# A change to a kernel

A Trainium2 kernel in Tile. Each change is traced through the code before it is run; then its result is given, and at the end why.

## The inputs

The reference program's inputs, by name, type and shape:

~~~text
x: float32 [4096, 256]
adj: int32 [4096, 4096]
L0_gnn_W: float32 [256, 256]
L0_gnn_b_W: float32 [256]
L0_gnn_a_vec: float32 [512]
L0_gnn_b_a: float32 [1]
L1_gnn_W: float32 [256, 256]
L1_gnn_a: float32 [512, 1]
L2_gnn_W: float32 [4, 256, 64]
L2_gnn_a: float32 [4, 128]
L3_gnn_W: float32 [256, 256]
L3_gnn_a: float32 [512, 1]
L3_gnn_wtrans: float32 [512, 256]
~~~

## The kernel

This version passes the check below. Parts that the changes do not touch are left out, as marked.

~~~python
from contextlib import ExitStack
import concourse.bass as bass
import concourse.tile as tile
from concourse import mybir
from concourse.masks import make_identity
from concourse._compat import with_exitstack
F32 = mybir.dt.float32
F16 = mybir.dt.float16
BF16 = mybir.dt.bfloat16
U8 = mybir.dt.uint8
I32 = mybir.dt.int32
AF = mybir.ActivationFunctionType
ALU = mybir.AluOpType
AX = mybir.AxisListType
PSUM = bass.MemoryType.PSUM
P = 128
N = 4096
D = 256
NT = N // P
IB = 512
NIB = N // IB
IT = IB // P
CH = 4
NCH = NT // CH
SLOPE = 0.2
EPS = 1e-5
HEADS, DH = 4, 64
@with_exitstack
def dense_layers(ctx: ExitStack, tc: tile.TileContext, a: dict, out: bass.AP):
    nc = tc.nc
    const = ctx.enter_context(tc.tile_pool(name="const", bufs=1))
    gpool = ctx.enter_context(tc.tile_pool(name="g", bufs=1))
    wpool = ctx.enter_context(tc.tile_pool(name="w", bufs=2))
    prep = ctx.enter_context(tc.tile_pool(name="prep", bufs=1))
    mpool = ctx.enter_context(tc.tile_pool(name="mask", bufs=10))
    work = ctx.enter_context(tc.tile_pool(name="work", bufs=6))
    rows = ctx.enter_context(tc.tile_pool(name="rows", bufs=2))
    small = ctx.enter_context(tc.tile_pool(name="small", bufs=2))
    dram = ctx.enter_context(tc.tile_pool(name="dram", bufs=1, space=bass.MemoryType.DRAM))
    ps_acc = ctx.enter_context(tc.tile_pool(name="ps_acc", bufs=5, space=PSUM))
    ps_tp = ctx.enter_context(tc.tile_pool(name="ps_tp", bufs=1, space=PSUM))
    ps_mm = ctx.enter_context(tc.tile_pool(name="ps_mm", bufs=2, space=PSUM))
    ident = const.tile([P, P], F32, name="ident")
    make_identity(nc, ident)
    ones = const.tile([P, P], F32, name="ones")
    nc.gpsimd.memset(ones, 1.0)
    neghalf = const.tile([P, IT], F32, name="neghalf")
    nc.gpsimd.memset(neghalf, -0.5)
    mask_d = [dram.tile([P, NT, IB], U8, name=f"mask_d{ib}", tag=f"mask_d{ib}") for ib in range(NIB)]
    x_d = [
        [dram.tile([IB, D], F32, name=f"x{l}_d{ib}", tag=f"x{l}_d{ib}") for ib in range(NIB)]
        for l in range(3)
    ]
    def block_rows(ap):
        return ap.rearrange("(c p) d -> p c d", p=P)
    def x_rows(l, ib):
        if l == 0:
            return block_rows(a["x"][ib * IB : (ib + 1) * IB, :])
        return block_rows(x_d[l - 1][ib])
    def load_mask(l, ib, c, stage):
        m = mpool.tile([P, CH, IB], U8, name=f"m_{l}_{ib}_{c}", tag="m")
# ... lines 62 to 64 left out
        raw = stage.tile([P, CH, IB], I32, name=f"raw_{ib}_{c}", tag="raw")
# ... lines 66 to 71 left out
        nc.vector.tensor_scalar(m, raw, 0.0, None, op0=ALU.is_gt)
# ... lines 73 to 76 left out
    def weights(l):
        L = Layer()
        L.l = l
        L.heads = (1, 1, HEADS, 2)[l]
        ncols = (D + 2, D + 2, D + 2 * HEADS, 2 * D + 4)[l]
        L.w = wpool.tile([P, 2, ncols], F32, name=f"w{l}", tag="w")
        L.bias = None
        if l == 2:
# ... lines 85 to 89 left out
            wt = prep.tile([DH, HEADS, D], F32, name="wt2", tag="wt")
            nc.sync.dma_start(wt, a["L2_WT"].rearrange("h o i -> o h i"))
            av = prep.tile([DH, HEADS, 2], F32, name="av2", tag="av")
            nc.sync.dma_start(av, a["L2_av"])
            ps = ps_mm.tile([P, 2, 2 * HEADS], F32, name="wa2", tag="mm")
# ... lines 95 to 117 left out
        wt = prep.tile([P, 2, D], F32, name=f"wt{l}", tag="wt")
        nc.sync.dma_start(wt, a[srcT].rearrange("(c p) i -> p c i", p=P))
        av = prep.tile([P, 2, 2], F32, name=f"av{l}", tag="av")
        nc.sync.dma_start(av, a[f"L{l}_av"])
        ps = ps_mm.tile([P, 2, 2], F32, name=f"wa{l}", tag="mm")
# ... lines 123 to 139 left out
        if l == 0:
            L.bias = prep.tile([1, D + 2], F32, name="bias0", tag="bias")
            nc.sync.dma_start(L.bias[:, 0:D], a["L0_bW_row"])
            ba = prep.tile([1, 1], F32, name="ba0", tag="ba")
            nc.sync.dma_start(ba, a["L0_ba"])
            bc = prep.tile([P, 2], F32, name="bc0", tag="bc")
            nc.sync.dma_start(bc, a["L0_bW_col"])
            pb = ps_mm.tile([1, 2], F32, name="pb0", tag="mm")
# ... lines 148 to 154 left out
    def node_tiles(L, gc_pool):
        l, H = L.l, L.heads
        tags = (("ga",), ("gb",), ("ga",), ("gb", "gc"))[l]
        L.g = []
        for tag in tags:
            g = (gc_pool if tag == "gc" else gpool).tile(
                [P, NT, D + 1 if tag == "gc" else D + HEADS], F32, name=f"g{l}_{tag}", tag=tag
            )
            L.g.append(g)
        L.st = small.tile([P, NT, 2 * H], F32, name=f"st{l}", tag="st")
        L.c = small.tile([P, NT, H], F32, name=f"c{l}", tag="c")
        L.hs = small.tile([P, 2, NT], F32, name=f"hs{l}", tag="hs")
    def project(L, ib, xb):
        l, H = L.l, L.heads
        mv = small.tile([P, IT, 2], F32, name=f"mv_{l}_{ib}", tag="mv")
        for it in range(IT):
            st6 = small.tile([P, 6], F32, name=f"st6_{l}_{ib}_{it}", tag="st6")
            nc.vector.bn_stats(st6, xb[:, it, :])
            nc.vector.bn_aggr(mv[:, it, :], st6)
        rstd = small.tile([P, IT], F32, name=f"rstd_{l}_{ib}", tag="rstd")
        nc.vector.tensor_scalar(rstd, mv[:, :, 1], EPS, None, op0=ALU.add)
        nc.gpsimd.tensor_tensor(rstd, rstd, neghalf, op=ALU.pow)
        for it in range(IT):
            jt = ib * IT + it
            z = rows.tile([P, D], F32, name=f"z_{l}_{jt}", tag="z")
            nc.vector.tensor_scalar(
                z, xb[:, it, :], mv[:, it, 0:1], rstd[:, it : it + 1], op0=ALU.subtract, op1=ALU.mult
            )
            nc.vector.scalar_tensor_tensor(z, z, 0.0, z, op0=ALU.is_gt, op1=ALU.mult)
            tp = ps_tp.tile([P, 2, P], F32, name=f"hTp_{l}_{jt}", tag="tp")
            for c in range(2):
                nc.tensor.transpose(tp[:, c, :], z[:, c * P : (c + 1) * P], ident)
            hT = rows.tile([P, 2, P], F32, name=f"hT_{l}_{jt}", tag="hT")
            for c in range(2):
                nc.scalar.activation(
                    hT[:, c, :], tp[:, c, :], AF.Identity, accum_out=L.hs[:, c, jt : jt + 1]
                )
            for k in range(2 if l == 3 else 1):
                n = D if k else D + 2 * H
                ps = ps_mm.tile([P, n], F32, name=f"pj_{l}_{jt}_{k}", tag="mm")
                for c in range(2):
                    nc.tensor.matmul(
                        ps,
                        lhsT=hT[:, c, :],
                        rhs=L.w[:, c, k * (D + 4) : k * (D + 4) + n],
                        start=(c == 0),
                        stop=(c == 1 and L.bias is None),
                    )
                if L.bias is not None:
                    nc.tensor.matmul(ps, lhsT=ones[0:1, :], rhs=L.bias, start=False, stop=True)
                g = L.g[k]
                if k == 0:
                    nc.scalar.copy(L.st[:, jt, :], ps[:, D : D + 2 * H])
                    nc.scalar.activation(L.c[:, jt, :], L.st[:, jt, H : 2 * H], AF.Exp, scale=SLOPE - 1.0)
                if l == 2:
                    nc.scalar.activation(g[:, jt, D : D + H], ps[:, D + H : D + 2 * H], AF.Exp)
                    for h in range(H):
                        cols = slice(h * DH, (h + 1) * DH)
                        nc.scalar.activation(
                            g[:, jt, cols], ps[:, cols], AF.Copy, scale=g[:, jt, D + h : D + h + 1]
                        )
                else:
                    nc.scalar.activation(g[:, jt, D : D + 1], L.st[:, jt, H + k : H + k + 1], AF.Exp)
                    nc.scalar.activation(
                        g[:, jt, 0:D], ps[:, 0:D], AF.Copy, scale=g[:, jt, D : D + 1]
                    )
    def column_sums(L):
        L.sums = []
        hs = small.tile([P, 2, 1], F32, name=f"hsum_{L.l}", tag="hsum", bufs=1)
        nc.vector.tensor_reduce(hs, L.hs, AX.X, ALU.add)
        for k in range(len(L.g)):
            ps = ps_mm.tile([P, D], F32, name=f"cs_{L.l}_{k}", tag="mm")
# ... lines 227 to 234 left out
            s = small.tile([P, D + 1], F32, name=f"sum_{L.l}_{k}", tag=f"sum{k}", bufs=1)
            nc.scalar.copy(s[:, 0:D], ps)
            nc.gpsimd.memset(s[:, D : D + 1], float(N))
            if L.bias is not None:
                pb = ps_mm.tile([P, D], F32, name=f"csb_{L.l}", tag="mm")
# ... lines 240 to 244 left out
    def target_rows(L, ib):
        grow = rows.tile([P, L.heads, IB], F32, name=f"grow_{L.l}_{ib}", tag="grow")
        for h in range(L.heads):
            ps = ps_mm.tile([P, IT, P], F32, name=f"sT_{L.l}_{ib}_{h}", tag="mm")
            for it in range(IT):
                jt = ib * IT + it
                nc.tensor.transpose(
                    ps[:, it, :], L.st[:, jt, h : h + 1].to_broadcast([P, P]), ident
                )
            nc.scalar.activation(
                grow[:, h, :], ps.rearrange("p a b -> p (a b)"), AF.Exp, scale=1.0 - SLOPE
            )
        return grow
    def weight(L, jt, h, grow, m):
        p = work.tile([P, IB], F32, name=f"p_{L.l}_{h}_{jt}", tag="p")
        op = ALU.min if L.l == 3 and h == 1 else ALU.max
        nc.vector.scalar_tensor_tensor(
            p, grow[:, h, :], L.c[:, jt, h : h + 1], m[:, jt % CH, :], op0=op, op1=ALU.mult
        )
        return p
    def attend(L, ib, h, grow, masks):
        accs = [
            ps_acc.tile([P, D + 1], F32, name=f"acc_{L.l}_{ib}_{h}_{it}", tag="acc")
# ... lines 268 to 280 left out
    def attend_heads(L, ib, grow, masks):
        accs = [
            ps_acc.tile([P, IB], F32, name=f"acc_{L.l}_{ib}_{k}", tag="acc") for k in range(3)
# ... lines 284 to 303 left out
    def elu_add(dst, y, x, name):
        n = rows.tile([P, D], F32, name=f"n_{name}", tag="elu_n", bufs=1)
        nc.vector.tensor_scalar(n, y, 0.0, None, op0=ALU.min)
        e = rows.tile([P, D], F32, name=f"ee_{name}", tag="elu_e", bufs=1)
        nc.scalar.activation(e, n, AF.Exp)
        nc.vector.tensor_sub(y, y, n)
        nc.vector.tensor_add(y, y, x)
        nc.vector.scalar_tensor_tensor(dst, e, -1.0, y, op0=ALU.add, op1=ALU.add)
    def heads_end(L, ib, accs, xb, xn):
        o = rows.tile([P, 3, IB], F32, name=f"o_{ib}", tag="o", bufs=1)
        for k in range(3):
            nc.scalar.copy(o[:, k, :], accs[k])
        for it in range(IT):
            tp = ps_tp.tile([P, 3, P], F32, name=f"oT_{ib}_{it}", tag="tp")
            for k in range(3):
                nc.tensor.transpose(tp[:, k, :], o[:, k, it * P : (it + 1) * P], ident)
            rz = small.tile([P, HEADS], F32, name=f"rz_{ib}_{it}", tag="rz4")
# ... lines 321 to 331 left out
    def attend_end(L, ib, h, accs, xb, xn):
        u = f"{L.l}_{ib}_{h}"
        for it in range(IT):
            acc = accs[it]
            y = rows.tile([P, D + 1], F32, name=f"y_{u}_{it}", tag="y")
            empty = small.tile([P, 1], F32, name=f"empty_{u}_{it}", tag="empty")
            nc.vector.tensor_scalar(empty, acc[:, D : D + 1], 0.0, None, op0=ALU.is_equal)
            nc.vector.scalar_tensor_tensor(y, L.sums[h], empty, acc, op0=ALU.mult, op1=ALU.add)
            rz = small.tile([P, 1], F32, name=f"rz_{u}_{it}", tag="rz")
# ... lines 341 to 354 left out
    def run_layer(L, nxt, stage):
# ... lines 356 to 358 left out
        for ib in range(NIB):
            xb = rows.tile([P, IT, D], F32, name=f"xb_{l}_{ib}", tag="xb")
            nc.sync.dma_start(xb, x_rows(l, ib))
            xn = rows.tile([P, IT, D], F32, name=f"xn_{l}_{ib}", tag="xn", bufs=1)
# ... lines 363 to 370 left out
            nc.gpsimd.dma_start(block_rows(dst), xn)
            if nxt is not None:
                project(nxt, ib, xn)
    def next_layer(l, gc_pool=None):
        L = weights(l)
        node_tiles(L, gc_pool)
        return L
    L0 = next_layer(0)
    for ib in range(NIB):
        xb = rows.tile([P, IT, D], F32, name=f"xb_in_{ib}", tag="xb")
        nc.sync.dma_start(xb, x_rows(0, ib))
        project(L0, ib, xb)
    with tc.tile_pool(name="stage", bufs=2) as stage:
# ... lines 384 to 387 left out
    with tc.tile_pool(name="gc", bufs=1) as gc_pool:
# ... lines 389 to 391 left out
DP = CH
JT = NT - DP
TS0 = IT
DENSE = (4, 2, 1, 1)
ORDER = (None, (0, 4, 1, 5, 2, 6, 3, 7), (0, 4, 5, 6, 7, 2, 1, 3), (0, 2, 3, 4, 5, 6, 7, 1))
LISTED0 = 48
GR = 4
GP = P // GR
QUADS = (0,) * IT + (2,) * IT + (1,) * (NT - 2 * IT)
SHARED = (0,) * IT + (4, 3, 2, 2, 5, 5, 4, 4, 4, 4, 4, 3, 3, 3, 3, 3, 2, 3, 2, 2, 2, 2, 2, 2, 2, 2, 2, 1)
CAPS = tuple(GR * q + s for q, s in zip(QUADS, SHARED))
MAXCAP = max(CAPS)
OFFS = [sum(QUADS[:T]) + sum(SHARED[:T]) for T in range(NT + 1)]
NLIST = OFFS[NT]
BASE = 1 << 14
HALF = N // 2
LH = (1, 1, HEADS, 2)
PART = (D + 2, D + 2, DH + 2, D + 2)
GW = tuple(h * p for h, p in zip(LH, PART))
MW = IB // 4
MASKS_IN = {1: (2, False), 2: (1, False), 3: (1, True)}
FRONT = tuple(MW * ((l, False) in MASKS_IN.values()) for l in range(4))
TW = tuple(FRONT[l] + GW[l] + MW * ((l, True) in MASKS_IN.values()) for l in range(4))
LEAD = (0, 2, 3, 6)
RUN = 2
OWN0 = 7
HW = MW // 2
TURNS = (4, 5, 6, 1, 7, 2, 3)
@with_exitstack
def list_layers(ctx: ExitStack, tc: tile.TileContext, a: dict, out: bass.AP, flag):
    nc = tc.nc
    const = ctx.enter_context(tc.tile_pool(name="s_const", bufs=1))
    keep = ctx.enter_context(tc.tile_pool(name="s_keep", bufs=1))
    work = ctx.enter_context(tc.tile_pool(name="s_work", bufs=7))
    rows = ctx.enter_context(tc.tile_pool(name="s_rows", bufs=2))
    small = ctx.enter_context(tc.tile_pool(name="s_small", bufs=4))
    dram = ctx.enter_context(tc.tile_pool(name="s_dram", bufs=1, space=bass.MemoryType.DRAM))
    ps_acc = ctx.enter_context(tc.tile_pool(name="s_acc", bufs=6, space=PSUM))
    ps_mm = ctx.enter_context(tc.tile_pool(name="s_mm", bufs=2, space=PSUM))
    ident = const.tile([P, P], F32, name="s_ident")
    make_identity(nc, ident)
    ones = const.tile([P, P], F32, name="s_ones")
    nc.gpsimd.memset(ones, 1.0)
    eps = const.tile([P, 1], F32, name="s_eps")
    nc.gpsimd.memset(eps, EPS)
    minus = const.tile([P, 1], F32, name="s_minus")
    nc.gpsimd.memset(minus, -1.0)
    nc.scalar.preload_act_table_set("natural_log_exp_and_others")
    onesb = const.tile([P, P], F16, name="s_onesb")
    nc.gpsimd.memset(onesb, 1.0)
    tri = const.tile([P, P], F16, name="s_tri")
# ... lines 443 to 448 left out
    places = const.tile([P, NT - TS0], F32, name="places")
    for T in range(TS0, NT):
        nc.gpsimd.memset(places[:, T - TS0 : T - TS0 + 1], float(2 * BASE + P * SHARED[T]))
    pause = const.tile([P, 256], F32, name="pause")
    gathers = [0]
    def gather(dst, src, index_ap, offset):
        nc.gpsimd.indirect_dma_start(
            out=dst,
            out_offset=None,
            in_=src,
            in_offset=bass.IndirectOffsetOnAxis(ap=index_ap, axis=0),
            element_offset=offset,
        )
        gathers[0] += 1
        if gathers[0] % RUN == 0:
            nc.gpsimd.memset(pause, 0.0)
    x = keep.tile([P, NT, D], F32, name="x")
    mpre = keep.tile([P, DP, N], U8, name="mpre")
    mlist = keep.tile([P, NLIST, P], U8, name="mlist")
    den0 = keep.tile([P, NT], F32, name="den0")
    over = keep.tile([P, NT - TS0], F32, name="over")
    table = [dram.tile([N + 1, TW[l]], F32, name=f"table{l}", tag=f"table{l}") for l in range(4)]
    mask_t = {
        b: dram.tile([N + 1, IB], U8, name=f"mask_t{b}", tag=f"mask_t{b}")
        for b in range(NIB)
        if b not in MASKS_IN and b != OWN0
    }
    table_own = dram.tile([N + 1, HW + GW[0] + HW], F32, name="table_own", tag="table_own")
    def table_rows(t, jt):
        r0 = jt // CH * CH * P
        r0 += 1 if r0 >= HALF else 0
        return t[r0 : r0 + CH * P, :].rearrange("(p k) d -> p k d", k=CH)
    def feature_rows(l, jt):
        return table_rows(table[l], jt)[:, :, FRONT[l] : FRONT[l] + GW[l]]
    def mask_rows(b, jt):
        if b not in MASKS_IN:
            return table_rows(mask_t[b], jt)
        l, behind = MASKS_IN[b]
        c0 = FRONT[l] + GW[l] if behind else 0
        return table_rows(table[l], jt)[:, :, c0 : c0 + MW].bitcast(U8)
# ... lines 489 to 491 left out
    def weights(l, pool, prep, q):
        L = layers[l] = Layer()
        L.l = l
        L.H, L.part = LH[l], PART[l]
        ncols = D + 3 * L.H + (D if l == 3 else 0)
        L.w = pool.tile([P, 2, ncols], F32, name=f"s_w{l}", tag=f"s_w{l}")
        L.s = small.tile([P, NT, L.H], F32, name=f"s_s{l}", tag=f"s_s{l % 2}", bufs=1)
        L.ready = [False] * NT
        L.bias = None
        L.table = table[l]
        L.made = False
        L.making = make_weights(L, pool, prep, q)
        return L
    def make_weights(L, pool, prep, q):
        l = L.l
        if l == 2:
# ... lines 508 to 512 left out
            wt = prep.tile([DH, HEADS, D], F32, name="s_wt2", tag="wt")
            q.dma_start(wt, a["L2_WT"].rearrange("h o i -> o h i"))
            av = prep.tile([DH, HEADS, 2], F32, name="s_av2", tag="av")
            q.dma_start(av, a["L2_av"])
            yield 15.0
            ps = ps_mm.tile([P, 2, 2 * HEADS], F32, name="s_wa2", tag="mm")
# ... lines 519 to 547 left out
        wt = prep.tile([P, 2, D], F32, name=f"s_wt{l}", tag="wt")
        q.dma_start(wt, a[srcT].rearrange("(c p) i -> p c i", p=P))
        av = prep.tile([P, 2, 2], F32, name=f"s_av{l}", tag="av")
        q.dma_start(av, a[f"L{l}_av"])
        if l == 0:
            L.bias = prep.tile([1, D + 2], F32, name="s_bias0", tag="s_bias")
            q.dma_start(L.bias[:, 0:D], a["L0_bW_row"])
            ba = prep.tile([1, 1], F32, name="s_ba0", tag="ba")
            q.dma_start(ba, a["L0_ba"])
            bc = prep.tile([P, 2], F32, name="s_bc0", tag="bc")
            q.dma_start(bc, a["L0_bW_col"])
        yield 15.0
        ps = ps_mm.tile([P, 2, 2], F32, name=f"s_wa{l}", tag="mm")
# ... lines 561 to 576 left out
        if l == 0:
            pb = ps_mm.tile([1, 2], F32, name="s_pb0", tag="mm")
# ... lines 579 to 584 left out
            pb = ps_mm.tile([P, D + 2], F32, name="s_pbb", tag="mm")
            nc.tensor.matmul(pb, lhsT=ones[0:1, :], rhs=L.bias, start=True, stop=True)
            L.bias = const.tile([P, D + 3], F32, name="s_bias_all")
# ... lines 588 to 591 left out
        L.made = True
    posts, lists_q = [], []
    clock = [0.0]
    def push(queue, work, delay=0.0):
        queue.append([work, clock[0] + delay])
    def pump(queue, n, width=1, force=False):
        k = 0
        while n and k < min(width, len(queue)):
            if queue[k][1] > clock[0] and not force:
                k += 1
                continue
            n -= 1
            try:
                queue[k][1] = clock[0] + (next(queue[k][0]) or 0.0)
            except StopIteration:
                queue.pop(k)
    def ensure(done):
        while not done():
            assert posts
            pump(posts, 1, force=True)
    stored = [-1] * NT
    def node_rows(L, T0):
        u = f"{L.l}_{T0}"
        tiles = (T0, T0 + 1)
        while any(stored[T] < L.l - 1 for T in tiles) or not L.made:
            yield
        mv = small.tile([P, 2, 2], F32, name=f"s_mv_{u}", tag="mv")
        for k, T in enumerate(tiles):
            st6 = small.tile([P, 6], F32, name=f"s_st6_{u}_{k}", tag="st6")
            nc.vector.bn_stats(st6, x[:, T, :])
            nc.vector.bn_aggr(mv[:, k, :], st6)
            yield
        r = small.tile([P, 3, 2], F32, name=f"s_r_{u}", tag="r")
        nc.scalar.activation(r[:, 0], mv[:, :, 1], AF.Ln, bias=eps)
        nc.scalar.activation(r[:, 0], r[:, 0], AF.Exp, scale=-0.5)
        zs = []
        for k, T in enumerate(tiles):
            z = rows.tile([P, D], F32, name=f"s_z_{u}_{k}", tag="z", bufs=4)
            (nc.gpsimd if L.l == 0 else nc.vector).tensor_scalar(z, x[:, T, :], mv[:, k, 0:1], 0.0, op0=ALU.subtract, op1=ALU.max)
            zs.append(z)
        if L.bias is not None:
            for T in tiles:
                nc.gpsimd.tensor_add(x[:, T, :], x[:, T, :], L.bias[:, 0:D])
        yield 1.5
        nc.vector.scalar_tensor_tensor(r[:, 1], mv[:, :, 1], EPS, r[:, 0], op0=ALU.add, op1=ALU.mult)
        nc.vector.scalar_tensor_tensor(r[:, 1], r[:, 1], -0.5, r[:, 0], op0=ALU.mult, op1=ALU.mult)
        nc.vector.scalar_tensor_tensor(r[:, 2], r[:, 1], 1.5, r[:, 0], op0=ALU.add, op1=ALU.mult)
        hTs = []
        for k, T in enumerate(tiles):
            tp = ps_mm.tile([P, 2, P], F32, name=f"s_tp_{u}_{k}", tag="mm")
            for c in range(2):
                nc.tensor.transpose(tp[:, c, :], zs[k][:, c * P : (c + 1) * P], ident)
            hT = rows.tile([P, 2, P], F32, name=f"s_hT_{u}_{k}", tag="hT")
            nc.scalar.copy(hT, tp)
            hTs.append(hT)
            yield
        yield 1.5
        for k, T in enumerate(tiles):
            g = L.rows(T)
            yield from project(L, T, g, hTs[k], r[:, 2, k : k + 1])
            L.ready[T] = True
            if L.l == 0 and T % CH == CH - 1:
                nc.sync.dma_start(feature_rows(L.l, T), L.g[:, T - CH + 1 : T + 1, :])
            elif L.l > 0:
                nc.sync.dma_start(feature_rows(L.l, T)[:, T % CH, :], g)
    def rows_of(L, pool):
        def f(T):
            if T < DP:
                return L.pre[:, T, :]
            return pool.tile([P, GW[L.l]], F32, name=f"s_g_{L.l}_{T}", tag="gout", bufs=3)
        return f
    def project(L, T, g, hT, r):
        l, H, n = L.l, L.H, L.part
        u = f"{l}_{T}"
        re = small.tile([P, H], F32, name=f"s_re_{u}", tag=f"re{H}")
        parts = g.rearrange("p (h n) -> p h n", h=H)
        for k in range(2 if l == 3 else 1):
            cols = D if k else D + 3 * H
            ps = ps_mm.tile([P, cols], F32, name=f"s_pj_{u}_{k}", tag="mm")
            for c in range(2):
                nc.tensor.matmul(
                    ps,
                    lhsT=hT[:, c, :],
                    rhs=L.w[:, c, k * (D + 6) : k * (D + 6) + cols],
                    start=(c == 0),
                    stop=(c == 1),
                )
            if k == 0:
                t = ps[:, D + H : D + 3 * H]
                if L.bias is not None:
                    for i in range(2):
                        nc.scalar.activation(
                            g[:, D + i : D + i + 1],
                            t[:, i : i + 1],
                            AF.Exp,
                            scale=r,
                            bias=L.bias[:, D + 1 + i : D + 2 + i],
                        )
                    nc.scalar.activation(
                        L.s[:, T, :], ps[:, D : D + H], AF.Identity, scale=r, bias=L.bias[:, D : D + 1]
                    )
                else:
                    nc.scalar.activation(
                        parts[:, :, n - 2 : n], t.rearrange("p (h k) -> p h k", h=H), AF.Exp, scale=r
                    )
                    nc.scalar.activation(L.s[:, T, :], ps[:, D : D + H], AF.Copy, scale=r)
                nc.scalar.activation(re, parts[:, :, n - 2], AF.Copy, scale=r)
            if l == 2:
                nc.vector.tensor_tensor(
                    parts[:, :, 0:DH],
                    ps[:, 0:D].rearrange("p (h o) -> p h o", h=H),
                    re.unsqueeze(2).to_broadcast([P, H, DH]),
                    op=ALU.mult,
                )
            else:
                nc.scalar.activation(parts[:, k, 0:D], ps[:, 0:D], AF.Copy, scale=re[:, k : k + 1])
            yield
    def list_constants(pool):
        place = pool.tile([P, P, JT // 2], F16, name="place")
        nc.gpsimd.iota(
            place, pattern=[[1, P], [0, JT // 2]], base=0, channel_multiplier=0, allow_small_or_imprecise_dtypes=True
        )
        code = pool.tile([P, IT, JT], F16, name="code")
        n = NT // 2 - DP
        for t in range(IT):
            for part, tiles, base in ((code[:, t, 0:n], n, DP * P - HALF), (code[:, t, n:], NT // 2, 1)):
                nc.gpsimd.iota(
                    part,
                    pattern=[[CH * P, tiles // CH], [1, CH]],
                    base=base,
                    channel_multiplier=CH,
                    allow_small_or_imprecise_dtypes=True,
                )
        pure = pool.tile([P, IT * GR, JT + 1], F16, name="pure")
        nc.gpsimd.iota(
            pure[:, :, 0:1],
            pattern=[[0, IT], [GP, GR], [0, 1]],
            base=P,
            channel_multiplier=0,
            allow_small_or_imprecise_dtypes=True,
        )
        shared = pool.tile([P, IT, JT + 1], F16, name="shared")
        nc.gpsimd.memset(shared[:, :, 0:1], float(2 * P))
        going = pool.tile([P, IT * GR, JT + 1], F16, name="going")
        nc.gpsimd.memset(going, 1.0)
        nc.gpsimd.memset(going[:, :, 0:1], 0.0)
        return place, code, pure, shared, going
    def list_sources(ib, seen, pool, consts):
# ... lines 740 to 742 left out
        quads = QUADS[ib * IT]
        cap = max(CAPS[ib * IT : (ib + 1) * IT])
        blocks_of = [GP * g + quads - 1 - k for k in range(quads) for g in range(GR)]
        blocks_of += [P + k for k in range(cap - GR * quads)]
        def places_of(mine, width, name):
            pre = ps_mm.tile([P, width, JT], F32, name=f"pre_{name}_{ib}", tag="mm")
            nc.tensor.matmul(pre, lhsT=tri, rhs=mine[:, :, 1:], start=True, stop=True)
            tot = ps_mm.tile([P, width * (JT + 1)], F32, name=f"tot_{name}_{ib}", tag="mm")
            nc.tensor.matmul(tot, lhsT=onesb, rhs=mine.rearrange("p a j -> p (a j)"), start=True, stop=True)
            yield 0.5
            off = pool.tile([P, width, JT + 1], F32, name=f"off_{name}_{ib}", tag=f"off_{name}")
# ... lines 754 to 764 left out
        used = pool.tile([P, IT * GR, JT], F16, name=f"used_{ib}", tag="used")
        nc.vector.tensor_scalar(used, seen, 0.0, None, op0=ALU.is_gt)
        yield
        count = pool.tile([P, IT, JT], F32, name=f"count_{ib}", tag="count")
        nc.vector.tensor_reduce(count, used.rearrange("p (t g) j -> p t j g", g=GR), AX.X, ALU.add)
        one = pool.tile([P, IT, JT], F16, name=f"one_{ib}", tag="one")
        nc.vector.tensor_scalar(one, count, 1.0, None, op0=ALU.is_equal)
# ... lines 772 to 779 left out
        pos, _ = yield from places_of(pure, IT * GR, "p")
        yield
        place_p = pool.tile([P, IT, JT], F32, name=f"place_p_{ib}", tag="place_p")
        nc.vector.tensor_reduce(place_p, pos.rearrange("p (t g) j -> p t j g", g=GR), AX.X, ALU.min)
        whole = pool.tile([P, IT, JT], I32, name=f"whole_{ib}", tag="whole")
# ... lines 785 to 787 left out
        outside = pool.tile([P, IT, JT], F32, name=f"outside_{ib}", tag="outside")
        nc.vector.tensor_scalar(outside, whole, float(P * quads), None, op0=ALU.is_ge)
        nc.vector.scalar_tensor_tensor(outside, place_p, float(BASE), outside, op0=ALU.is_ge, op1=ALU.max)
        nc.vector.scalar_tensor_tensor(
            place_p, outside, 4.0 * BASE, place_p, op0=ALU.mult, op1=ALU.add
# ... lines 793 to 798 left out
        posi = pool.tile([P, IT, JT], I32, name=f"posi_{ib}", tag="posi")
        nc.vector.tensor_tensor(posi, pos, place_p, op=ALU.min)
        yield
        low = pool.tile([P, 2, IT, JT], I32, name=f"low_{ib}", tag="low")
        nc.vector.tensor_scalar(low[:, 0], posi, P - 1, None, op0=ALU.bitwise_and)
        nc.vector.tensor_scalar(low[:, 1], posi, 7, None, op0=ALU.logical_shift_right)
        lof = pool.tile([P, IT, JT], F16, name=f"lof_{ib}", tag="lof")
        nc.vector.tensor_copy(lof, low[:, 0])
        hib = pool.tile([P, n], F16, name=f"hib_{ib}", tag="hib")
        nc.vector.tensor_copy(hib, low[:, 1].rearrange("p t j -> p (t j)"))
        yield
        val = pool.tile([P, MAXCAP, n], F16, name=f"val_{ib}", tag="val")
# ... lines 811 to 822 left out
        def one_hot(T, j):
            first = pool.tile([P, P, half], F16, name=f"first_{T}_{j}", tag="first", bufs=2)
            nc.vector.tensor_tensor(
                first,
                place,
                lof[:, T % IT, j : j + half].unsqueeze(1).to_broadcast([P, P, half]),
                op=ALU.is_equal,
            )
            return first
# ... lines 832 to 834 left out
        for t in range(IT):
            T = ib * IT + t
            cap = CAPS[T]
            ps = None
            for j in range(JT):
# ... lines 840 to 845 left out
                if ps is None:
                    ps = ps_mm.tile([P, MAXCAP], F32, name=f"idx_ps_{T}", tag="mm")
# ... lines 848 to 856 left out
            idx = keep.tile([P, cap], I32, name=f"idx_{T}", tag=f"idx_{T}")
# ... lines 858 to 862 left out
    def list_order(T):
        q = QUADS[T]
        return [GR * q + k for k in range(SHARED[T])] + list(range(GR * q))
    def mask_slot(T, k):
        q = QUADS[T]
        if k >= GR * q:
            return OFFS[T] + k - GR * q, 0, P
        return OFFS[T] + SHARED[T] + k // GR, k % GR * GP, (k % GR + 1) * GP
    masks_of = [(T, k) for T in range(DENSE[0] * IT, OWN0 * IT) for k in list_order(T)]
    def gather_masks(n, tile=None):
        for T, k in list(masks_of):
            if not n or tile is None and T not in index:
                break
            if tile in (None, T):
                slot, c0, c1 = mask_slot(T, k)
                gather(mlist[:, slot, c0:c1], mask_t[T // IT], index[T][:, k : k + 1], T % IT * P + c0)
                masks_of.remove((T, k))
                n -= 1
    def find_flag():
        bad = small.tile([P, 4], F32, name="bad", tag="bad", bufs=1)
        nc.vector.tensor_reduce(bad[:, 0:1], over, AX.X, ALU.max)
        nc.vector.tensor_reduce(bad[:, 1:2], den0, AX.X, ALU.min)
        nc.vector.tensor_scalar(bad[:, 2:4], bad[:, 0:2], 0.0, None, op0=ALU.is_gt)
        nc.vector.tensor_scalar(bad[:, 3:4], bad[:, 3:4], -1.0, 1.0, op0=ALU.mult, op1=ALU.add)
        nc.vector.tensor_add(bad[:, 2:3], bad[:, 2:3], bad[:, 3:4])
        yield
        ps = ps_mm.tile([1, 1], F32, name="bad_ps", tag="mm")
        nc.tensor.matmul(ps, lhsT=bad[:, 2:3], rhs=ones[:, 0:1], start=True, stop=True)
        yield
        nc.vector.tensor_scalar(flag, ps, 0.0, None, op0=ALU.is_gt)
    def target_rows(L, T0, nt, big, nact):
        w = nt * P
        grow = (L.big if big else L.pool).tile(
            [P, L.H, w], F32, name=f"s_grow_{L.l}_{T0}", tag=big or "grow", bufs=None if big == "growb" else 2
        )
        per = max(1, 512 // w)
        for h0 in range(0, L.H, per):
            hs = range(h0, min(L.H, h0 + per))
            ps = ps_mm.tile([P, len(hs), nt, P], F32, name=f"s_sT_{L.l}_{T0}_{h0}", tag="mm")
            for h in hs:
                for it in range(nt):
                    nc.tensor.transpose(
                        ps[:, h - h0, it, :], L.s[:, T0 + it, h : h + 1].to_broadcast([P, P]), ident
                    )
            cut = min(max(L.H - nact, hs.start), hs.stop)
            for h1, h2, scale in ((hs.start, cut, 1.0 - SLOPE), (cut, hs.stop, SLOPE - 1.0)):
                if h1 < h2:
                    nc.scalar.activation(
                        grow[:, h1:h2, :],
                        ps[:, h1 - h0 : h2 - h0].rearrange("p h a b -> p h (a b)"),
                        AF.Exp,
                        scale=scale,
                    )
        return grow
    class Unit:
        def __init__(u, L, T0, nt, n, get, big=None, heads=None, like=None, cost=1.7, nact=0, rates=(2, 0, 0), per=1, quads=0):
            u.L, u.T0, u.nt, u.n, u.get, u.big = L, T0, nt, n, get, big
            u.heads = list(range(L.H) if heads is None else heads)
            u.like, u.cost, u.nact, u.rates = like, cost, nact, rates
            u.per, u.quads = per, quads
            u.on_end = None
            u.grow = u.accs = None
            u.steps = {}
        def plan(u):
            return [(u, i) for i in range(u.n)]
        def is_ready(u):
            return all(u.L.ready[u.T0 : u.T0 + u.nt])
        def prepare(u):
            if u.grow is None and u.like:
                u.like.prepare()
                u.grow = u.like.grow
            if u.grow is None:
                ensure(u.is_ready)
                u.grow = target_rows(u.L, u.T0, u.nt, u.big, u.nact)
        def fetch(u, i):
            u.prepare()
            u.steps[i] = u.get(i)
        def begin(u, i):
            if (u.L.l, u.T0, i) in quad_masks:
                nc.scalar.copy(*quad_masks.pop((u.L.l, u.T0, i)))
            if u.nact and i < u.n - u.quads:
                heads, g, m = u.steps[i]
                w = work.tile([P, u.L.H, P], F32, name=f"s_p_{u.L.l}_{u.T0}_{i}", tag="p")
                n = u.L.part
                for h in range(u.L.H - u.nact, u.L.H):
                    nc.scalar.activation(
                        w[:, h, :], u.grow[:, h, :], AF.Relu, scale=g[h][:, n - 1 : n], bias=minus
                    )
                u.steps[i] += (w,)
        def weigh_quad(u, i):
            L, H, n = u.L, u.L.H, u.L.part
            heads, g, m = u.steps[i]
            p = work.tile([P, H, P], F32, name=f"s_p_{L.l}_{u.T0}_{i}", tag="p")
# ... lines 956 to 958 left out
            own = H - u.nact if L.l == 2 else H
            runs = [(0, own, ALU.max), (own, H, ALU.mult)] if L.l < 3 else [(0, 1, ALU.max), (1, 2, ALU.min)]
            for h0, h1, op in runs:
                if h0 < h1:
# ... lines 963 to 968 left out
            if u.nact:
                nc.vector.scalar_tensor_tensor(
# ... lines 971 to 973 left out
                    m.unsqueeze(1).to_broadcast([P, u.nact, P]),
                    op0=ALU.max,
                    op1=ALU.mult,
                )
            u.steps[i] = heads, g, p
        def multiply_quad(u, heads, g, p, last):
            n = u.L.part
            for h in heads:
                for k in range(GR):
                    part = slice(k * GP, (k + 1) * GP)
                    acc = u.accs[0][part, h, :] if u.L.l == 2 else u.accs[0][h][part, :]
                    nc.tensor.matmul(
                        acc,
                        lhsT=p[:, h, part],
                        rhs=g[:, k, h * n : (h + 1) * n - 1],
                        start=False,
                        stop=last,
                        skip_group_check=True,
                    )
        def weigh(u, i):
            if i >= u.n - u.quads:
                u.weigh_quad(i)
                return
            L, w, n = u.L, u.nt * P, u.L.part
            heads, g, m = u.steps[i][:3]
            if u.nact:
                p = u.steps[i][3]
            else:
                p = work.tile([P, len(heads), w], F32, name=f"s_p_{L.l}_{u.T0}_{i}_{heads[0]}", tag="p")
            own = len(heads) - u.nact
            for k, h in enumerate(heads[:own]):
                nc.vector.scalar_tensor_tensor(
# ... lines 1006 to 1008 left out
                    m,
                    op0=ALU.min if L.l == 3 and h == 1 else ALU.max,
                    op1=ALU.mult,
                )
# ... lines 1013 to 1022 left out
        def multiply(u, i):
            L, n = u.L, u.L.part - 1
            heads, g, p = u.steps.pop(i)
            if (L.l, u.T0, i) in copies:
                nc.scalar.copy(*copies.pop((L.l, u.T0, i)))
            first, last = i < u.per, i >= u.n - u.per
            if i >= u.n - u.quads:
                u.multiply_quad(heads, g, p, last)
            elif L.l == 2 and u.nt == 1:
                u.multiply_rows(g, p, first, last)
            elif L.l == 2:
                u.multiply_heads(heads, g, p, first, last)
            else:
                if first:
                    u.accs = [
                        {
                            h: ps_acc.tile([P, n], F32, name=f"s_acc_{L.l}_{u.T0 + it}_{h}", tag="acc")
                            for h in u.heads
                        }
                        for it in range(u.nt)
                    ]
                for it in range(u.nt):
                    for k, h in enumerate(heads):
                        nc.tensor.matmul(
# ... lines 1047 to 1055 left out
        def multiply_rows(u, g, p, first, last):
            if first:
                u.accs = [ps_acc.tile([P, HEADS, DH + 1], F32, name=f"s_acch_{u.T0}", tag="acc")]
# ... lines 1059 to 1068 left out
        def multiply_heads(u, heads, g, p, first, last):
            if first:
                if heads[0] == 0:
                    u.accs = []
                u.accs.append(
                    ps_acc.tile([DH + 1, u.nt * P], F32, name=f"s_accm_2_{u.T0}_{heads[0]}", tag="acc")
# ... lines 1075 to 1084 left out
        def end(u):
            l = u.L.l
            for it in range(u.nt):
                T = u.T0 + it
                if l == 0:
                    end0(T, u.accs[it])
                else:
                    work = end2(u, it, T) if l == 2 else (end1 if l == 1 else end3)(T, u.accs[it])
                    push(posts, work, (4.0, 5.0 if u.nt == 1 else 2.5, 0.0)[l - 1])
                if l < 3 and T % 2:
                    push(posts, node_rows(layers[l + 1], T - 1))
            if u.on_end:
                u.on_end()
    def end0(T, acc):
        acc = acc[0]
        nc.vector.tensor_copy(den0[:, T : T + 1], acc[:, D : D + 1])
        rz = small.tile([P, 1], F32, name=f"s_rz_0_{T}", tag="rz")
        nc.vector.reciprocal(rz, den0[:, T : T + 1])
        nc.vector.scalar_tensor_tensor(
            x[:, T, :], acc[:, 0:D], rz, x[:, T, :], op0=ALU.mult, op1=ALU.add
        )
        stored[T] = 0
    def elu_add(dst, y, scale, T, u):
        e = layers[1].big.tile([P, D], F32, name=f"s_e_{u}", tag="elu_e", bufs=2)
        r = layers[1].big.tile([P, D], F32, name=f"s_er_{u}", tag="elu_r", bufs=2)
        nc.scalar.activation(e, y, AF.Exp, scale=scale)
        nc.scalar.activation(r, y, AF.Relu, scale=scale)
        yield 1.5
        nc.vector.scalar_tensor_tensor(r, e, 1.0, r, op0=ALU.min, op1=ALU.add)
        nc.vector.scalar_tensor_tensor(dst, r, -1.0, x[:, T, :], op0=ALU.add, op1=ALU.add)
    def end1(T, acc):
        acc = acc[0]
        rz = small.tile([P, 1], F32, name=f"s_rz_1_{T}", tag="rz")
        nc.vector.reciprocal(rz, acc[:, D : D + 1])
        yield from elu_add(x[:, T, :], acc[:, 0:D], rz, T, f"1_{T}")
        stored[T] = 1
    def end2(u, it, T):
        big = layers[2].big
        if u.nt == 1:
            tp = u.accs[0]
        else:
            o = big.tile([DH + 1, HEADS, P], F32, name=f"s_o_{T}", tag="o", bufs=2)
            for h in range(HEADS):
                nc.scalar.copy(o[:, h, :], u.accs[h][:, it * P : (it + 1) * P])
            yield 1.0
            tp = ps_mm.tile([P, HEADS, DH + 1], F32, name=f"s_oT_{T}", tag="mm")
# ... lines 1131 to 1135 left out
        rz = small.tile([P, HEADS], F32, name=f"s_rz_2_{T}", tag="rz4")
        nc.vector.reciprocal(rz, tp[:, :, DH])
        y = layers[2].own.tile([P, HEADS, DH], F32, name=f"s_y2_{T}", tag="y2", bufs=2)
# ... lines 1139 to 1144 left out
    def end3(T, acc):
        big = layers[3].own
        rz = small.tile([P, 2], F32, name=f"s_rz_3_{T}_{len(acc)}", tag="rz2")
        if 0 in acc:
            y = firsts[T] = big.tile(
                [P, D], F32, name=f"s_y_{T}", tag="y2" if len(acc) > 1 else "yb", bufs=2 if len(acc) > 1 else IT
            )
            nc.vector.reciprocal(rz[:, 0:1], acc[0][:, D : D + 1])
            nc.scalar.activation(y, acc[0][:, 0:D], AF.Copy, scale=rz[:, 0:1])
        if 1 in acc:
# ... lines 1155 to 1159 left out
            o = big.tile([P, D], F32, name=f"s_out_{T}", tag="out", bufs=3)
            yield from elu_add(o, y, -1.0, T, f"3_{T}")
            nc.sync.dma_start(out[T * P : (T + 1) * P, :], o)
    def run(plan):
        n = len(plan)
        for p in range(n + LEAD[3]):
            if p + 4 < n and plan[p + 4][1] == 0 and plan[p + 4][0].is_ready():
                plan[p + 4][0].prepare()
            for lead, stage in zip(LEAD, (Unit.fetch, Unit.begin, Unit.weigh, Unit.multiply)):
                if 0 <= p - lead < n:
                    stage(*plan[p - lead])
            if p >= LEAD[3]:
                u = plan[p - LEAD[3]][0]
                clock[0] += u.cost
                pump(posts, u.rates[0], width=2)
                pump(lists_q, u.rates[1])
                gather_masks(u.rates[2])
    def listed_sources(L, T, pool):
        heads = list(range(L.H))
        l, n = L.l, L.part
        at, behind = MASKS_IN.get(T // IT, (-1, False))
        own = at == l
        more = 0 if not own else (T % IT + 1 if behind else IT - T % IT) * MW // IT
        source, first_col = L.table, FRONT[l]
        if T // IT == OWN0:
# ... lines 1185 to 1191 left out
        def gather_rows(dst, k):
            gather(dst, source, index[T][:, k : k + 1], first_col - front)
        def get(i):
# ... lines 1195 to 1198 left out
            ensure(lambda: all(L.ready))
            while T not in index:
                pump(lists_q, 1, force=True)
            if at < 0:
# ... lines 1203 to 1205 left out
            if k < SHARED[T]:
                wide = pool.tile([P, width], F32, name=f"s_gg_{l}_{T}_{k}", tag="gg")
# ... lines 1208 to 1214 left out
            wide = pool.tile([P, GR, width], F32, name=f"s_gq_{l}_{T}_{q}", tag="gq", bufs=2)
# ... lines 1216 to 1225 left out
    prep = making.enter_context(tc.tile_pool(name="s_prep", bufs=1, side="right"))
    lists_p = making.enter_context(tc.tile_pool(name="s_lists", bufs=1, side="right"))
    with ExitStack() as phase:
        stage = phase.enter_context(tc.tile_pool(name="s_stage", bufs=4))
        mpool = phase.enter_context(tc.tile_pool(name="s_mask", bufs=5))
        gpool = phase.enter_context(tc.tile_pool(name="s_g0", bufs=1))
        big0 = phase.enter_context(tc.tile_pool(name="s_big0", bufs=2))
        gat0 = phase.enter_context(tc.tile_pool(name="s_gather0", bufs=4))
        def load_x(b):
            nc.sync.dma_start(
                x[:, b * IT : (b + 1) * IT, :],
                a["x"][b * IB : (b + 1) * IB, :].rearrange("(c p) d -> p c d", p=P),
            )
            for T in (b * IT, b * IT + 2):
                push(posts, node_rows(L0, T))
        def zero_rows():
            zero = prep.tile([1, 2 * D], F32, name="zero", tag="wt")
            nc.gpsimd.memset(zero, 0.0)
            for b in mask_t:
                nc.sync.dma_start(mask_t[b][HALF : HALF + 1, :], zero[:, 0 : IB // 4].bitcast(U8))
            for t, width in (*zip(table, TW), (table_own, GW[0] + MW)):
                for k in range(0, width, D + 2):
                    n = min(D + 2, width - k)
                    nc.sync.dma_start(t[HALF : HALF + 1, k : k + n], zero[:, 0:n])
        L0 = weights(0, prep, prep, nc.scalar)
        next(L0.making)
        L0.g = gpool.tile([P, NT, GW[0]], F32, name="g0")
# ... lines 1253 to 1264 left out
        waiting, turns = {}, list(TURNS)
        def load():
            n = len(loaded)
            if n == len(order):
                return
            ib, c = order[n]
            loaded[order[n]] = []
            for h in range(2):
                raw = stage.tile([P, half, IB], I32, name=f"s_raw_{ib}_{c}_{h}", tag="raw")
# ... lines 1274 to 1281 left out
        def mask_chunk(ib, c):
# ... lines 1283 to 1285 left out
            m = (
                mpre[:, :, ib * IB : (ib + 1) * IB]
                if c == 0
                else mpool.tile([P, CH, IB], U8, name=f"s_m_{ib}_{c}", tag="m")
# ... lines 1290 to 1298 left out
            if ib > 0:
                if c == 0:
                    seen[ib] = lists_p.tile([P, IT * GR, JT], BF16, name=f"seen_{ib}", tag="seen", bufs=4)
                else:
                    nc.vector.tensor_reduce(
# ... lines 1304 to 1307 left out
                        AX.X,
                        ALU.max,
                    )
                if c == NCH - 1:
                    waiting[ib] = list_sources(ib, seen[ib], lists_p, consts)
                    while turns and turns[0] in waiting:
                        push(lists_q, waiting.pop(turns.pop(0)))
            return m
        def behind(c):
            if c + 4 < NIB:
                load_x(c + 4)
            if c == 4:
                zero_rows()
            if c == 5:
                L1 = weights(1, const, prep, nc.sync)
                L1.pre = keep.tile([P, DP, GW[1]], F32, name="pre1")
                L1.rows = rows_of(L1, rows)
                L1.pool = rows
                next(L1.making)
                push(posts, L1.making, 15.0)
# ... lines 1328 to 1349 left out
        for _ in L0.making:
            pass
        plan, listed = [], []
# ... lines 1353 to 1373 left out
    shared_p = ctx.enter_context(tc.tile_pool(name="s_shared", bufs=1))
    stream = ctx.enter_context(tc.tile_pool(name="s_stream", bufs=3))
    gat = ctx.enter_context(tc.tile_pool(name="s_gather", bufs=6))
    layers[1].big = shared_p
    def later_layers():
        late = ctx.enter_context(tc.tile_pool(name="s_late", bufs=1, side="right"))
        for l in (2, 3):
            L = weights(l, late, late, nc.sync)
            L.pre = late.tile([P, DP, GW[l]], F32, name=f"pre{l}")
            L.rows = rows_of(L, late)
            L.pool = L.own = late
            L.big = shared_p
        def late_weights():
            for l in (2, 3):
                yield from layers[l].making
        push(posts, late_weights())
    plan = []
    for l in (1, 2, 3):
        L = layers[l]
        def all_sources(L, T0, nt, heads, per):
# ... lines 1394 to 1397 left out
            def get(i):
# ... lines 1399 to 1404 left out
                if jt % CH == 0 and k == 0:
                    ensure(lambda: all(L.ready[jt : jt + CH]))
                    gt = stream.tile(
# ... lines 1408 to 1410 left out
                    mt = stream.tile([P, CH, nt * P], U8, name=f"s_ms_{L.l}_{T0}_{jt}_{heads[0]}", tag="ms")
# ... lines 1412 to 1440 left out
        tiles = []
# ... lines 1442 to 1472 left out
def gat_layers(tc: tile.TileContext, a: dict, out: bass.AP):
    nc = tc.nc
    with tc.tile_pool(name="flag", bufs=1) as pool:
        flag = pool.tile([1, 1], I32, name="flag")
        with tc.manual_schedule(engines={mybir.EngineType.Pool}):
            list_layers(tc, a, out, flag)
        again = nc.values_load(flag[0:1, 0:1], min_val=0, max_val=1)
        with tc.If(again > 0):
            dense_layers(tc, a, out)
def kernel(**inputs):
# ... lines 1483 to 1486 left out
    def a_columns(x):
        return x.reshape(2, 2, P).transpose(2, 1, 0)
# ... lines 1489 to 1509 left out
    for name, x in laid.items():
        x = np.ascontiguousarray(x)
        arrays[f"in_{name}"] = x
        args[name] = nc.dram_tensor(
            f"in_{name}", x.shape, mybir.dt.from_np(x.dtype), kind="ExternalInput"
        ).ap()
    out = nc.dram_tensor("out_0", (N, D), F32, kind="ExternalOutput").ap()
# ... lines 1517 to 1520 left out
~~~

## The check

Each version is built for the chip and then run in the instruction-level simulator with its race detector on. The run must end, and the outputs must be finite and agree with the reference within bounds. A version can fail by a data race, a semaphore race, a deadlock, NaN or inf, wrong values, a read of memory that it has not written, or a refusal by the build. The simulator fills memory that was never written with NaN and refuses most reads of bytes that still belong to an earlier tile. Tile gives a tile its slot at its first write; tiles of one tag take their slots in the order in which the code first writes them, while other ready work may be reordered; a deadlock over slots is found when the kernel is built. The race detector takes semaphore waits and drains, with what follows from them, as order. Queue order serves between TensorE's matmuls and transposes, except in the row-tile case below; on another engine it does not order a compute instruction's write after an earlier compute instruction's read, whatever the distance. It also counts as data races, when nothing orders them, two engines on one PSUM bank and 32-partition quadrant, reads included; two matmuls from different row tiles of one tiling mode into one bank and quadrant; and two Pool instructions in which different Q7 cores both read or both write the same 16 partitions, the cores being counted from each operand's start partition. A wait on an engine's compute instruction covers its earlier compute instructions. Most reads of SBUF or PSUM bytes last written under another tensor's name are refused, padding included.

## Change 1, to the kernel above

~~~diff
--- before.py
+++ after.py
@@ -416,6 +416,7 @@
 RUN = 2
 OWN0 = 7
 HW = MW // 2
+GAP = 2.5
 TURNS = (4, 5, 6, 1, 7, 2, 3)
 @with_exitstack
 def list_layers(ctx: ExitStack, tc: tile.TileContext, a: dict, out: bass.AP, flag):
@@ -605,12 +606,22 @@
                 queue[k][1] = clock[0] + (next(queue[k][0]) or 0.0)
             except StopIteration:
                 queue.pop(k)
+    turn, among = [0.0], [False]
+    def in_turn():
+        if not among[0]:
+            return 0.0
+        turn[0] = max(turn[0] + GAP, clock[0])
+        return turn[0] - clock[0]
     def ensure(done):
         while not done():
             assert posts
             pump(posts, 1, force=True)
     stored = [-1] * NT
+    order_of, done_rows = {}, [0]
     def node_rows(L, T0):
+        order_of[L.l, T0] = len(order_of)
+        return node_hops(L, T0)
+    def node_hops(L, T0):
         u = f"{L.l}_{T0}"
         tiles = (T0, T0 + 1)
         while any(stored[T] < L.l - 1 for T in tiles) or not L.made:
@@ -636,16 +647,17 @@
         nc.vector.scalar_tensor_tensor(r[:, 1], mv[:, :, 1], EPS, r[:, 0], op0=ALU.add, op1=ALU.mult)
         nc.vector.scalar_tensor_tensor(r[:, 1], r[:, 1], -0.5, r[:, 0], op0=ALU.mult, op1=ALU.mult)
         nc.vector.scalar_tensor_tensor(r[:, 2], r[:, 1], 1.5, r[:, 0], op0=ALU.add, op1=ALU.mult)
+        while order_of[L.l, T0] != done_rows[0]:
+            yield 0.5
         hTs = []
         for k, T in enumerate(tiles):
+            yield in_turn()
             tp = ps_mm.tile([P, 2, P], F32, name=f"s_tp_{u}_{k}", tag="mm")
             for c in range(2):
                 nc.tensor.transpose(tp[:, c, :], zs[k][:, c * P : (c + 1) * P], ident)
             hT = rows.tile([P, 2, P], F32, name=f"s_hT_{u}_{k}", tag="hT")
             nc.scalar.copy(hT, tp)
             hTs.append(hT)
-            yield
-        yield 1.5
         for k, T in enumerate(tiles):
             g = L.rows(T)
             yield from project(L, T, g, hTs[k], r[:, 2, k : k + 1])
@@ -654,6 +666,7 @@
                 nc.sync.dma_start(feature_rows(L.l, T), L.g[:, T - CH + 1 : T + 1, :])
             elif L.l > 0:
                 nc.sync.dma_start(feature_rows(L.l, T)[:, T % CH, :], g)
+        done_rows[0] += 1
     def rows_of(L, pool):
         def f(T):
             if T < DP:
@@ -667,6 +680,7 @@
         parts = g.rearrange("p (h n) -> p h n", h=H)
         for k in range(2 if l == 3 else 1):
             cols = D if k else D + 3 * H
+            yield max(1.5, in_turn())
             ps = ps_mm.tile([P, cols], F32, name=f"s_pj_{u}_{k}", tag="mm")
             for c in range(2):
                 nc.tensor.matmul(
@@ -705,7 +719,6 @@
                 )
             else:
                 nc.scalar.activation(parts[:, k, 0:D], ps[:, 0:D], AF.Copy, scale=re[:, k : k + 1])
-            yield
     def list_constants(pool):
         place = pool.tile([P, P, JT // 2], F16, name="place")
         nc.gpsimd.iota(
@@ -933,6 +946,7 @@
                 u.grow = u.like.grow
             if u.grow is None:
                 ensure(u.is_ready)
+                turn[0] = max(turn[0], clock[0]) + (GAP if among[0] else 0.0)
                 u.grow = target_rows(u.L, u.T0, u.nt, u.big, u.nact)
         def fetch(u, i):
             u.prepare()
@@ -1126,7 +1140,7 @@
             o = big.tile([DH + 1, HEADS, P], F32, name=f"s_o_{T}", tag="o", bufs=2)
             for h in range(HEADS):
                 nc.scalar.copy(o[:, h, :], u.accs[h][:, it * P : (it + 1) * P])
-            yield 1.0
+            yield max(1.0, in_turn())
             tp = ps_mm.tile([P, HEADS, DH + 1], F32, name=f"s_oT_{T}", tag="mm")
             for h in range(HEADS):
                 nc.tensor.transpose(
@@ -1168,6 +1182,7 @@
             for lead, stage in zip(LEAD, (Unit.fetch, Unit.begin, Unit.weigh, Unit.multiply)):
                 if 0 <= p - lead < n:
                     stage(*plan[p - lead])
+            among[0] = any(v.nt == 1 for v, _ in plan[p : p + 8])
             if p >= LEAD[3]:
                 u = plan[p - LEAD[3]][0]
                 clock[0] += u.cost
~~~

### Trace

1. The hunks in order.
- `GAP = 2.5`: a Python constant.
- `turn`, `among`, `in_turn()`, `order_of`, `done_rows`: Python state. `node_rows` becomes a plain function that numbers the call and returns the generator `node_hops`.
- `node_hops`: a gate `while order_of[L.l, T0] != done_rows[0]: yield 0.5` after the writes of tags `mv`, `st6`, `r`, `z`. The yield moves in front of the transposes (tags `mm`, `hT`), and the two yields behind them go.
- `done_rows[0] += 1` at the end of `node_hops`.
- `project`: a yield before `ps` (tag `mm`) is written, and the last yield removed; touches `re{H}` and `gout`.
- `prepare`, `end2`, `run`: only the values of `turn`, `among` and one delay.
No instruction, shape, pool or operand is added. Only the trace order changes.

2. Can the tracing loop for ever? `ensure` calls `pump(posts, 1, force=True)` with width 1, so only `posts[0]` advances. If `posts[0]` were gated behind a generator later in the queue, Python would spin. The number is assigned when `node_rows(...)` is evaluated as the argument of `push`, in `load_x` and in `Unit.end`. `push` appends and `pop(k)` keeps relative order, so queue order equals `order_of`. A `node_hops` at the head has all earlier ones popped, each after `done_rows[0] += 1`, so its number equals `done_rows[0]`. Keys: `load_x` gives (0, 4b) and (0, 4b+2); `end` gives (l+1, T-1) for odd T and l < 3. Layers 1 to 3 could repeat a key only if a tile ended twice; the plan lines are left out. On the printed lines the head is never gated.

3. How many generators are open? `pump(posts, u.rates[0], width=2)` touches indices 0 and 1 only. Apart from `L1.making`, which gets its first `next` before it is pushed, an entry first runs at index 0 or 1 and its index only falls, so at most two such entries of `posts` are started and unfinished. Call them A (index 0) and B (index 1). With n = 2 and B gated: `k` does not advance after a step, but `yield 0.5` sets the time past `clock[0]`, so the next pass does `k += 1` and the loop ends. Other `pump` calls, if any, are left out.

4. Does B's early part deadlock on slots? B now runs to the gate while A is unfinished.
- `z` has `bufs=4`: A holds two, B two, total four.
- `mv` and `r` come from `s_small`, 4 slots; two are live.
- `st6`: each is read by `bn_aggr` directly after its write.
A third `node_hops` starts only after A is popped, when all readers of A's tiles are traced. Every slot wait points to an instruction traced earlier.

5. Tag `hT`, pool `s_rows`, 2 slots. One generator writes `hT` k=0 and k=1, read by the matmuls of `project` for its two tiles. The gate holds B before its first `nc.scalar.copy(hT, tp)` until A has traced every matmul. So B's `hT` k=0 waits on A's matmuls, which stand earlier on the TensorE queue. The gate line closes this; at most two `hT` are live.

6. Tag `mm`, pool `s_mm`, 2 banks. Is a tile held across a moved yield? In `node_hops`, `tp` is written by two transposes and read by `nc.scalar.copy` with no yield between. In `project`, the yield precedes `ps = ps_mm.tile(...)`; the matmuls and all ScalarE and VectorE reads follow with no yield, for k=0 and, in layer 3, k=1. The two matmuls with `start=(c == 0)` stay adjacent in the trace, and two live tiles never share a bank, so no other group enters the bank of `ps` while it is live. In `end2` only the yield value changes. Other holders across a yield include these: `places_of` holds `pre` and `tot` across `yield 0.5`, and `list_sources` holds `idx_ps`, both on `lists_q`; `find_flag` holds `bad_ps`. A third `mm` write traced in the window of `pre` and `tot` would wait on a reader traced later. Such windows depend on the clock, which the new delays shift. The reader of `pre` is in left-out lines 754 to 764. Only Pool is under `manual_schedule`, so the other engines' ready work may be reordered, and the later reader can run first when it does not depend on the waiting tile. No printed line makes `off` depend on a `node_hops` tile. No cycle is shown, but this remains the least closed point.

7. Tiles created before the new yield in `project`. `re` and `g` (tag `gout`, 3 slots) are created, then the yield occurs. A slot is given at the first write, which follows the yield: `g` by the Exp activation, `re` by the Copy. Only one generator is past the gate, so `gout` tiles are first written in order T0, T0+1, each followed by its DMA to `feature_rows`. In layer 3 `re` lives across the k=1 yield; tag `re2` has 4 slots and one user. This fits.

8. The flag `L.ready[T]`. Before, a yield stood between the last activation and `L.ready[T] = True`; now none does. `L.ready[T] = True` and the `dma_start` into the table follow without a yield. So `ensure(lambda: all(L.ready))` still returns only after every `feature_rows` write of that layer in `node_hops` is traced, and the gathers of these rows come behind them. For layer 0 the DMA at `T % CH == CH - 1` reads `L.g[:, T-3 : T+1]`: for T=3, tiles 0 and 1 come from (0,0), number 0, and tiles 2 and 3 from (0,2), number 1. For T=31, (0,28) precedes (0,30). The gate makes the earlier pair finish first, so these bytes are written before the read.

9. The buffer `x`. `node_hops` reads `x[:, T, :]` and adds the bias before its gate, and `L.ready` is set later. `end0` for T follows `prepare`, which has `ensure(u.is_ready)`. The next layer's read is held by `stored[T] < L.l - 1`. Both guards are unchanged. Semaphores follow the traced dependencies, and no hand-placed wait is removed.

10. Accumulators, tag `acc`, 6 banks. The `end1`, `end2`, `end3` generators sit in `posts` and free them. A slower queue (delays of 2.5, index 1 blocked by a gated B) traces those readers later relative to new `ps_acc` writes. With `u.cost` 1.7 a step, one pair of tiles takes four turns, about 10 clock units or 6 steps, and a unit of `nt == 1` has several steps per tile. A late reader causes a cycle only if it needs something behind the waiting matmul. `end2` with `nt > 1` needs TensorE transposes, which TensorE may take first, being outside the manual schedule. The Pool order is fixed: gathers follow `ensure`, which forces the queue dry. The unit plans are left out, so the backlog cannot be counted.

11. Weighing. No printed line shows a race, unwritten read or illegal operand; values are unaffected by the reordering. The riskiest moved access is B's `hT` write into a slot of A, closed by `while order_of[L.l, T0] != done_rows[0]`. The remaining risk is a slot deadlock on `acc` or `mm` from the shifted trace order, possible but not shown. The forecast is a pass.

Verdict before the run: it passes the check (chance of passing: 77 in 100).

### Result

The version passed the check.

## Why change 1 passed

A near version deadlocked:

~~~text
DeadlockException: Deadlock detected!
Tile s_hT_1_6_1_2939 (needed by I-2940, InstTensorCopy from kernel.py::653) is waiting for a slot of tag 'hT' of pool 's_rows' (bufs=2); all of that tag's slots are held by s_hT_1_4_1_2803, s_hT_1_6_0_2851.
Tile tot_s_6_2995 (needed by I-2996, InstMatmult from kernel.py::757) is waiting for a slot of tag 'mm' of pool 's_mm' (bufs=2); all of that tag's slots are held by pre_s_6_2993, s_tp_1_6_1_2936.
Tile used_2_4859 (needed by I-4860, InstTensorScalarPtr from kernel.py::772) is waiting for a slot of tag 'used' of pool 's_lists' (bufs=1); all of that tag's slots are held by used_7_4262.
[cut]
~~~

From that version to this one:

~~~diff
--- before.py
+++ after.py
@@ -618,5 +618,9 @@
             pump(posts, 1, force=True)
     stored = [-1] * NT
+    order_of, done_rows = {}, [0]
     def node_rows(L, T0):
+        order_of[L.l, T0] = len(order_of)
+        return node_hops(L, T0)
+    def node_hops(L, T0):
         u = f"{L.l}_{T0}"
         tiles = (T0, T0 + 1)
@@ -644,4 +648,6 @@
         nc.vector.scalar_tensor_tensor(r[:, 1], r[:, 1], -0.5, r[:, 0], op0=ALU.mult, op1=ALU.mult)
         nc.vector.scalar_tensor_tensor(r[:, 2], r[:, 1], 1.5, r[:, 0], op0=ALU.add, op1=ALU.mult)
+        while order_of[L.l, T0] != done_rows[0]:
+            yield 0.5
         hTs = []
         for k, T in enumerate(tiles):
@@ -661,4 +667,5 @@
             elif L.l > 0:
                 nc.sync.dma_start(feature_rows(L.l, T)[:, T % CH, :], g)
+        done_rows[0] += 1
     def rows_of(L, pool):
         def f(T):
~~~

The weak place is tag `hT` in pool `s_rows`, which has `bufs=2`. Each pair of tiles writes two `hT` tiles, and a slot is freed only when the matmuls of `project` have read it. `pump(posts, u.rates[0], width=2)` steps two generators, and the moved `yield in_turn()` and `yield max(1.5, in_turn())` let them interleave between these points.

The gate `while order_of[L.l, T0] != done_rows[0]` stands before the first transpose, and `done_rows[0] += 1` follows the last `project`. One pair at a time therefore owns both `hT` slots, and every wait for an `hT` slot points to an instruction traced earlier.

The near version lacks the gate. Its message shows two pairs interleaved: `s_hT_1_6_1_2939` waits while `s_hT_1_4_1_2803` and `s_hT_1_6_0_2851` hold both slots. The blocked copy keeps `s_tp_1_6_1_2936` in an `mm` bank, `pre_s_6_2993` holds the other, and `tot_s_6_2995` waits. The projection that would free `s_hT_1_4_1_2803` needs an `mm` tile too, likely queued behind these; the message is cut there.

The rule is the builder's, seen in the message: a tag's tiles take slots in written order, and a slot returns only after its readers run. The kernel before the change had no gate; likely its shorter delays kept the pairs apart. That deadlock is found at build, so no program reaches a chip.

The trace in hindsight. Step 5 decided it: the gate keeps "at most two `hT`" live, and the near version's message shows the deadlock without it. Step 2 showed that the gate cannot spin the head of `posts`. Step 10 is wrong in two details that did not decide the result. A pair takes four turns only in layers 0 to 2; in layer 3 `project` yields twice per tile, which makes six. `ensure` stops as soon as its condition holds and need not empty `posts`, and the call of `gather_masks` in `run` issues gathers with no `ensure` of its own. Steps 2 and 10 rested on the left-out plan lines, step 3 on there being no wider `pump` call, and step 6 on the left-out reader of `pre`. The doubts of steps 6 and 10, a slot cycle on `mm` or `acc`, are settled for this build by the pass. The near version's message does show `mm` taking part, once an `hT` wait pinned `s_tp_1_6_1_2936`.

To carry over. When yields or delays are moved in generators that interleave while a Tile kernel is traced, count for each tag the tiles that all open generators can hold at once against `bufs`. Find the line that keeps a second generator from taking a slot before the first one's readers are traced.
